# A change to a kernel

A Trainium2 kernel in raw Bass. Each change is traced through the code before it is run; then its result is given, and at the end why.

## The inputs

From the reference program:

~~~python
kernel_name = 'mk_adj_ffn_d2_adj_r2_fc4cd4'
~~~

The reference program's inputs, by name, type and shape:

~~~text
x: float32 [8, 1024, 128]
adj: float32 [8, 1024, 1024]
L0_gnn_W_w: float32 [128, 128]
L0_gnn_W_b: float32 [128]
L0_gnn_A: float32 [128, 128]
L0_gnn_gate_w: float32 [1, 256]
L0_gnn_gate_b: float32 [1]
L0_ffn_gamma: float32 [128]
L0_ffn_beta: float32 [128]
L0_ffn_Wr: float32 [128, 8]
L0_ffn_br: float32 [8]
L0_ffn_W1: float32 [8, 128, 256]
L0_ffn_b1: float32 [8, 256]
L0_ffn_W2: float32 [8, 256, 128]
L0_ffn_b2: float32 [8, 128]
L1_gnn_W: float32 [128, 128]
L1_gnn_b: float32 [128]
L1_gnn_alpha: float32 []
L1_ffn_Wr: float32 [128, 8]
L1_ffn_br: float32 [8]
L1_ffn_ln_g: float32 [8, 128]
L1_ffn_ln_b: float32 [8, 128]
L1_ffn_W1: float32 [8, 128, 512]
L1_ffn_b1: float32 [8, 512]
L1_ffn_W2: float32 [8, 512, 128]
L1_ffn_b2: float32 [8, 128]
~~~

## The kernel

This version passes the check below. Parts that the changes do not touch are left out, as marked.

~~~python
import concourse.bass as bass
from concourse import mybir
from contextlib import ExitStack
import numpy as np
P = 128
D = 128
NB = 8
T = 8
NODES = P * T
NTOK = NB * NODES
E = 8
TOPK = 2
HID = (256, 512)
CH = tuple(h // P for h in HID)
EPS = 1e-5
BIG = 3.0e38
TILE = 256
HALVES = TILE // P
NTILES = -(-((NTOK * TOPK + E * (TILE - 1)) // TILE) // 8) * 8
REGION = NTOK + TILE
# ... lines 21 to 26 left out
WSCALE = 64.0
_WIDTHS = [
# ... lines 29 to 31 left out
    ("before", P), ("ones", P), ("rev", E), ("region", E), ("dest", T * TOPK), ("thresholds", NTOK // TILE),
    ("tile_rows", NTILES), ("tile_index", NTILES), ("pad_dest", PADS * HALVES),
]
COL, _at = {}, 0
for _n, _w in _WIDTHS:
    COL[_n] = (_at, _at + _w)
    _at += _w
NPARAM = _at
# ... lines 40 to 48 stand in the diff
ZL_ALL = 4
NPREP = 9
def moe_gnn(nc, x, adj, params, w1_0, w2_0, w1_1, w2_1, out):
    f32, f16, i32, u32 = mybir.dt.float32, mybir.dt.float16, mybir.dt.int32, mybir.dt.uint32
    ALU, ACT, AX = mybir.AluOpType, mybir.ActivationFunctionType, mybir.AxisListType
    ds = bass.ds
    ctx = ExitStack()
    with ctx:
        def sb(name, shape, dt=f32):
            return ctx.enter_context(nc.sbuf_tensor(name, shape, dt))
# ... lines 59 to 68 left out
        col = lambda name: par[:, COL[name][0]:COL[name][1]]
        tri16, ones16 = sb("tri16", [P, P], f16), sb("ones16", [P, P], f16)
        gwr, br0f, beta_b = sb("gwr", [P, E]), sb("br0f", [P, E]), sb("beta_b", [P, P])
# ... lines 72 to 79 left out
        base, tid = sb("base", [P, E]), sb("tid", [P, T * TOPK])
        xin = [sb(f"xin{i}", [P, T, D]) for i in range(2)]
        xc = [sb(f"xc{i}", [P, T, D]) for i in range(2)]
        yin = sb("yin", [P, T, TOPK, D])
        adjs = [sb(f"adj{i}", [P, T, NODES]) for i in range(2)]
        n1 = [sb(f"n1_{i}", [P, T, D]) for i in range(2)]
        n1T, hT = sb("n1T", [P, NODES]), sb("hT", [P, NODES])
        h = [sb(f"h{i}", [P, T, D + 1]) for i in range(2)]
        hpc = sb("hpc", [P, 2, 512])
        dif = sb("dif", [P, T, D])
        x3 = [sb(f"x3_{i}", [P, T, D]) for i in range(2)]
        z, zT = sb("z", [P, T, D]), sb("zT", [P, NODES])
        zrow = [sb(f"zrow{i}", [P, T, TOPK, ROW]) for i in range(2)]
# ... lines 93 to 104 stand in the diff
        m1, m2, c1, rt_d, rt_e, rt_w = (sb(n, [P, T]) for n in ("m1", "m2", "c1", "rt_d", "rt_e", "rt_w"))
        M = sb("M", [P, T + 1, E], f16)
        pos, pp = sb("pos", [P, T, E]), sb("pp", [P, TOPK, T, E])
        alias = lambda buf, a, b: buf[:, :, :].rearrange("p a b -> p (a b)")[:, a:b]
        yflat = yin[:, :, :, :].rearrange("p a b c -> p (a b c)")
        zplace = [yflat[:, i * HALVES * ROW:(i + 1) * HALVES * ROW] for i in range(7)] + [alias(xin[1], 0, HALVES * ROW)]
        zr = [a.rearrange("p (s f) -> p s f", s=HALVES) for a in zplace]
        ye = [alias(xin[0], i * HALVES * D, (i + 1) * HALVES * D).rearrange("p (s f) -> p s f", s=HALVES) for i in range(4)]
# ... lines 113 to 121 left out
        le = alias(n1[0], 0, NTILES * E).rearrange("p (i e) -> p i e", e=E)
        le2 = alias(n1[1], 0, NTILES * E).rearrange("p (i e) -> p i e", e=E)
        gt = alias(dif, 0, E * (NTOK // TILE)).rearrange("p (e k) -> p e k", e=E)
        tt = hT[:, 0:4 * E].rearrange("p (k e) -> p k e", e=E)
        ti = hT[:, 512:512 + 4 * NTILES].rearrange("p (k i) -> p k i", i=NTILES)
        bank = [ctx.enter_context(nc.psum_tensor(f"bank{i}", [P, 512], f32)) for i in range(8)]
        acc, trb, hb, pb = bank[0:2], bank[2:4], bank[4:6], bank[6:8]
# ... lines 129 to 132 left out
            sem(n) for n in ("s_par", "s_prep", "s_prepT", "s_tab", "s_tabc"))
        class Layer:
            def __init__(self, l):
                self.l = l
# ... lines 137 to 143 stand in the diff
                self.h_ready, self.h_done, self.acc_ready, self.acc_done = (
                    s("h_ready"), s("h_done"), s("acc_ready"), s("acc_done"))
                self.hT_ready, self.hp_ready, self.gate_e = s("hT_ready"), s("hp_ready"), s("gate_e")
                self.x3_stored, self.zhi = [s("x3_st0"), s("x3_st1")], s("zhi")
                self.lg_ready, self.rt_e, self.rank_ready = s("lg_ready"), s("rt_e"), s("rank_ready")
# ... lines 149 to 158 left out
        ROUNDS = NTILES // 8
        f_in, f_sum, f_out = [sem("f_in0"), sem("f_in1")], sem("f_sum"), [sem("f_out0"), sem("f_out1")]
        f_add, s_tick = sem("f_add"), sem("s_tick")
        class Steps:
            def __init__(self, eng, s, per_call):
# ... lines 164 to 179 stand in the diff
            with eng.Fori(1, NB // 2 - 1) as u:
                step(2 * u, u, 0, 2)
                step(2 * u + 1, u, 1, 3)
            step(NB - 2, NB // 2 - 1, 0, NB - 2)
            step(NB - 1, NB // 2 - 1, 1, NB - 1)
        def tiles(eng, step, expert=None):
            def run(first, u, least):
# ... lines 187 to 200 left out
        def _(sp):
            sp.dma_start(par[:, :], params).then_inc(s_par, 16)
            def load_x(l, b, u, j, least):
                y = LY[l]
                if least >= 2:
                    sp.wait_ge(y.kept, b - 1)
                src = x_v if l == 0 else xs_v[0]
# ... lines 208 to 214 stand in the diff
                if least >= 2:
                    sp.wait_ge(y.acc_ready, 2 * b - 2)
                elif l == 1:
                    sp.wait_ge(LY[0].acc_ready, 2 * NB)
                for c in range(4):
                    sp.dma_start(adjs[j][:, 2 * c:2 * c + 2, :],
                                 adj[ds(b * T + 2 * c, 2), :, :].rearrange("t p i -> p t i")).then_inc(y.adj_in[j][c], 16)
            def store_x3(l, b, j):
                sp.wait_ge(LY[l].cmb, CMB_ALL[l] * (b + 1))
                sp.dma_start(xs_v[l][ds(b * P, P), :, :], x3[j][:, :, :]).then_inc(LY[l].x3_stored[j], 16)
            def graph(l):
                if l == 1:
                    for s in y_st:
                        sp.wait_ge(s, 32 * ROUNDS)
                    for s in LY[0].x3_stored:
                        sp.wait_ge(s, FREE + 16 * (NB // 2))
# ... lines 231 to 243 left out
            def experts(l):
                y = LY[l]
                sp.wait_ge(s_tab, 3 * (l + 1))
                sp.wait_ge(y.pad_built, 2)
                for e in range(E):
                    first = sp.value_load(padtab[0:1, e:e + 1], min_val=e * REGION, max_val=e * REGION + NTOK)
# ... lines 250 to 257 left out
                for s in y.x3_stored:
                    sp.wait_ge(s, FREE + 16 * (NB // 2))
                def step(i, u, j, least, e):
                    row = sp.value_load(tab[0:1, 1, ds(i, 1)], min_val=0, max_val=ZROWS - TILE)
                    if least >= 8:
                        sp.wait_ge(y_st[j], 32 * (ROUNDS * l + u))
                    if least == NTILES - NSPARE:
                        sp.wait_ge(y.spare, 16 * NSPARE)
                    sp.dma_start(zr[j][:, :, :], zq[l][ds(row, TILE), :].rearrange("(s p) f -> p s f", p=P))\
                        .then_inc(zr_in[j], 16)
                    if l == 0 and least in (6, 7):
                        if least == 6:
                            sp.wait_ge(y.spare, 16 * NSPARE)
# ... lines 271 to 277 left out
            for s in y_st:
                sp.wait_ge(s, 32 * 2 * ROUNDS)
            for s in LY[1].x3_stored:
                sp.wait_ge(s, FREE + 16 * (NB // 2))
            def load_last(b, j):
                sp.dma_start(xin[j][:, :, :], xs_v[1][b * P:(b + 1) * P, :, :]).then_inc(f_in[j], 16)
                sp.dma_start(ylast[j], yq_v[1][b * P:(b + 1) * P, :, :, :]).then_inc(f_in[j], 16)
            load_last(0, 0)
            load_last(1, 1)
            for b in range(NB):
                j = b % 2
                sp.wait_ge(f_sum, b + 1)
                sp.dma_start(out_v[b * P:(b + 1) * P, :, :], xin[j][:, :, :]).then_inc(f_out[j], 16)
                if b + 2 < NB:
                    sp.wait_ge(f_out[j], 16 * (b // 2 + 1))
                    load_last(b + 2, j)
            for s in f_out:
# ... lines 295 to 305 stand in the diff
                if least >= 2:
                    act.wait_ge(y.cmb, CMB_ALL[l] * (n - 2) + CMB_USED[l])
                normalise(y, 0, n, n1[j], xin[j])
                act.activation(xc[j][:, :, :], xin[j][:, :, :], ACT.Copy).then_inc(y.kept, 1)
# ... lines 310 to 314 left out
            def t2_evac(l, n):
                y = LY[l]
                for hf in range(2):
                    act.wait_ge(y.t2_ready, 2 * n + hf + 1)
# ... lines 319 to 324 stand in the diff
                    act.wait_ge(y.zrow_free, FREE + n - 1)
                act.activation(zrow16[j][:, :, 0, 0:D], z[:, :, :], ACT.Copy).then_inc(y.zhi, 1)
            def gate_exp(n):
                act.wait_ge(LY[0].cmb, CMB_ALL[0] * n + CMB_USED[0])
                act.activation(ge[:, :], gl[:, :], ACT.Exp, scale=-1.0).then_inc(LY[0].gate_e, 1)
            def acc_evac(l, b, least, hf):
# ... lines 331 to 336 left out
                else:
                    act.activation(hpc[:, 0, :], acc[hf][:, :], ACT.Relu)
                    act.activation(hpc[:, 1, :], acc[hf][:, :], ACT.Relu, scale=-1.0).then_inc(y.acc_done, 1)
            def routing_exp(l, n):
                y = LY[l]
                act.wait_ge(y.r1, R1_ALL[l] * n + R1_GAP[l])
                act.activation(rt_e[:, :], rt_d[:, :], ACT.Exp).then_inc(y.rt_e, 1)
# ... lines 344 to 347 left out
            def graph(l):
# ... lines 349 to 354 left out
                for e in range(E):
                    j = e % 2
                    act.wait_ge(y.w_in[j], 32 * (e // 2 + 1))
                    act.activation(w1q[l][:, e, 0, :], wst[j][:, 0, 0:HID[l]], ACT.Copy,
                                   scale=g64[:, l, e:e + 1]).then_inc(y.w_hi, 1)
                    act.activation(w2q[l][:, e, 0, :], wst[j][:, 1, 0:HID[l]], ACT.Copy,
                                   scale=WSCALE).then_inc(y.w_hi, 1)
# ... lines 362 to 426 left out
        def _(pe):
# ... lines 428 to 435 left out
            def h_rows(l, n, least, groups):
                y = LY[l]
                w = col(f"wt{l}")
                for g in groups:
# ... lines 440 to 445 left out
                    for t in range(a, b):
                        ins = pe.matmul(hb[g % 2][:, (t - a) * (D + 1):(t - a) * (D + 1) + w.shape[1]],
                                        n1T[:, t * P:t * P + P], w, start=True, stop=True)
                    ins.then_inc(y.h_ready, 1)
            def aggregate(l, b, u, least, first, last):
                y, j = LY[l], least % 2
                for k in range(first, last):
# ... lines 453 to 459 left out
                    ins = pe.matmul(acc[hf][:, :], h[j][:, t, 0:D], adjs[j][:, t, 512 * hf:512 * hf + 512],
# ... lines 461 to 463 left out
            def hp_rows(l, n, least, groups):
                y = LY[l]
                for g in groups:
                    a, c = GROUPS[g]
                    if least >= 1 and g == 0:
                        pe.wait_ge(y.cmb, CMB_ALL[l] * (n - 1) + CMB_USED[l])
                    if g == 2:
                        pe.wait_ge(y.cmb, CMB_ALL[l] * n + CMB_GROUP[l])
                    else:
                        pe.wait_ge(y.hT_ready, 2 * n + g + 1)
                    for t in range(a, c):
                        o = (t - a) * (D + 1) if l == 0 else (t - a) * D
                        if l == 0:
                            ins = pe.matmul(pb[g % 2][:, o:o + D + 1], hT[:, t * P:t * P + P],
                                            col("ident_gate"), start=True, stop=True)
                        else:
                            ins = pe.transpose(pb[g % 2][:, o:o + D], hT[:, t * P:t * P + P], ident)
                    ins.then_inc(y.hp_ready, 1)
            def t2(l, n):
                y = LY[l]
                pe.wait_ge(y.norm[1], n + 1)
                for hf in range(2):
                    for t in range(4):
                        ins = pe.transpose(trb[hf][:, t * P:t * P + P], z[:, 4 * hf + t, :], ident)
                    ins.then_inc(y.t2_ready, 1)
            def logits(l, n, last):
# ... lines 490 to 492 left out
                if last:
                    pe.wait_ge(y.r1, R1_ALL[l] * (n - 1) + R1_LOGITS)
                for t in range(T):
                    ins = pe.matmul(hb[1][:, t * E:t * E + E], zT[:, t * P:t * P + P], w, start=True, stop=True)
                ins.then_inc(y.lg_ready, 1)
            def ranks(l, n, last):
                y = LY[l]
                pe.wait_ge(y.r1, R1_ALL[l] * (n + 1))
                if last:
                    pe.wait_ge(y.r2, R2_ALL * (n - 1) + R2_BASE)
                pe.matmul(hb[0][:, 0:(T + 1) * E], tri16[:, :], M[:, :, :], start=True, stop=False)
                for t in range(T):
                    ins = pe.matmul(hb[0][:, (t + 1) * E:(T + 1) * E], ones16[:, :],
                                    M[:, t:t + 1, :].to_broadcast([P, T - t, E]), start=False, stop=(t == T - 1))
                ins.then_inc(y.rank_ready, 1)
            def graph(l):
# ... lines 509 to 511 left out
                def expert_biases():
                    for e in range(E):
                        pe.wait_ge(y.w_in[e % 2], 32 * (e // 2 + 1))
                        beta = col("beta") if l == 0 else col("lnb")[:, e:e + 1]
                        for c in range(CH[l]):
                            k = e * CH[l] + c
                            ins = pe.matmul(pb[1][:, k:k + 1], wst[e % 2][:, 0, c * P:c * P + P], beta,
                                            start=True, stop=True)
# ... lines 520 to 542 stand in the diff
                        ranks(l, b - 2, False)
                    go(11, 13)
                    if least < NB - 1:
                        h_rows(l, b + 1, least + 1, (0, 1))
                    go(13, 15)
                    if least < NB - 1:
                        h_rows(l, b + 1, least + 1, (2,))
                    go(15, 16)
# ... lines 551 to 559 left out
            def experts(l):
# ... lines 561 to 565 left out
                def turn(i, u, least):
                    j, k = least % 8, least % 2
                    pe.wait_ge(zr_in[j], 16 * (ROUNDS * l + u + 1))
                    rows = zr[j][:, :, :].bitcast(f16)
                    for v in range(2):
                        for s in range(HALVES):
                            ins = pe.transpose(zt_ps[k][:, (2 * v + s) * P:(2 * v + s + 1) * P],
                                               rows[:, s, v * D:v * D + D], ident16[:, :])
                    ins.then_inc(y.zt_ready, 1)
                def up(i, e, least):
# ... lines 576 to 579 left out
                    for c in range(CH[l]):
                        o = hid_ps[k][c // 2][:, 256 * (c % 2):256 * (c % 2) + 256]
                        for n, (w, v) in enumerate(((0, 0), (0, 1), (1, 0))):
                            ins = pe.matmul(o, w1q[l][:, ds(e, 1), w, c * P:c * P + P],
# ... lines 584 to 586 left out
                def down(i, e, least):
                    k = least % 4
                    pe.wait_ge(y.h16, i + 1)
                    for c in range(CH[l]):
                        for n, (w, v) in enumerate(((0, 0), (0, 1), (1, 0))):
                            ins = pe.matmul(yT_ps[:, 0:TILE], w2q[l][:, ds(e, 1), w, c * P:c * P + P],
                                            h16[k][:, v, 256 * c:256 * c + 256],
                                            start=(c == 0 and n == 0), stop=(c == CH[l] - 1 and n == 2))
                    ins.then_inc(y.yT_ps, 1)
                def turn_back(i, least):
# ... lines 597 to 600 left out
                    for s in range(HALVES):
                        ins = pe.transpose(y_ps[:, s * P:s * P + P], yT[k][:, s * P:s * P + P], ident)
                    ins.then_inc(y.y_ps, 1)
# ... lines 604 to 620 left out
            pe.matmul(pb[0][:, 0:E], beta_b[:, :], col("wr0"), start=True, stop=True).then_inc(s_prepT, 1)
            for l in range(2):
                graph(l)
                experts(l)
        @block.vector
        def _(dve):
            V = nc.vector
# ... lines 628 to 668 stand in the diff
                    V.tensor_copy(tri16[:, :], col("before")),
                    V.tensor_copy(ones16[:, :], col("ones")),
                    V.tensor_copy(ident16[:, :], col("ident_gate")[:, 0:P]),
                    V.tensor_scalar(gwr[:, :], col("wr0"), col("gamma"), None, ALU.mult),
                    V.tensor_scalar(beta_b[:, :], col("ones"), col("beta"), None, ALU.mult),
                    V.tensor_scalar(g64[:, 0, :], col("ones")[:, 0:E], col("gamma"), WSCALE, ALU.mult, ALU.mult),
                    V.tensor_scalar(g64[:, 1, :], col("lng"), WSCALE, None, ALU.mult),
# ... lines 676 to 678 left out
                for ins in ops:
                    ins.then_inc(s_prep, 1)
                dve.wait_ge(s_prep, len(ops))
                assert len(ops) == NPREP
                dve.wait_ge(s_prepT, 1)
                tt_(br0f[:, :], pb[0][:, 0:E], col("br0"), ALU.add).then_inc(s_prep, 1)
# ... lines 685 to 702 stand in the diff
                        dve.wait_ge(y.acc_ready, 2 * n - 2)
                    for g, (a, b) in enumerate(GROUPS):
# ... lines 705 to 710 stand in the diff
                    if l == 0:
                        ins = V.scalar_tensor_tensor(out=o, in0=hpc[:, 0, :], scalar=0.2, in1=hpc[:, 0, :],
                                                     op0=ALU.mult, op1=ALU.max)
                    else:
                        ins = V.scalar_tensor_tensor(out=o, in0=hpc[:, 1, :], scalar=nalpha[:, 0:1],
                                                     in1=hpc[:, 0, :], op0=ALU.mult, op1=ALU.add)
                    ins.then_inc(y.hT_ready, 1)
                def route_1(n):
                    r1.begin(n)
# ... lines 720 to 759 stand in the diff
                    r2.end()
                def combine(b, u, j):
                    cmb.begin(b)
                    dve.wait_ge(y.x3_stored[j], FREE + 16 * u)
                    for g, (a, c) in enumerate(GROUPS):
                        dve.wait_ge(y.hp_ready, 3 * b + g + 1)
                        ps = pb[g % 2][:, 0:(c - a) * W].rearrange("p (t w) -> p t w", w=W)
                        if l == 0:
                            cmb.put(tt_(dif[:, a:c, :], n1[j][:, a:c, :], ps[:, :, 0:D], ALU.subtract))
                            cmb.put(tt_(x3[j][:, a:c, :], xc[j][:, a:c, :], ps[:, :, 0:D], ALU.add))
                            cmb.put(tt_(gl[:, a:c], h[j][:, a:c, D], ps[:, :, D], ALU.add))
                        else:
# ... lines 772 to 788 stand in the diff
                V.tensor_copy(tid[:, :], col("dest")).then_inc(y.reset, 1)
# ... lines 790 to 800 stand in the diff
                    V.scalar_tensor_tensor(out=w1q[l][:, e, 1, :], in0=wst[e % 2][:, 0, 0:HID[l]],
                                           scalar=g64[:, l, e:e + 1], in1=w1q[l][:, e, 0, :],
                                           op0=ALU.mult, op1=ALU.subtract).then_inc(y.w_lo, 1)
                    V.scalar_tensor_tensor(out=w2q[l][:, e, 1, :], in0=wst[e % 2][:, 1, 0:HID[l]],
                                           scalar=WSCALE, in1=w2q[l][:, e, 0, :],
# ... lines 806 to 873 stand in the diff
                V.tensor_copy(padtab[:, :], base[:, :]).then_inc(s_tab, 1)
            def experts(l):
                y = LY[l]
# ... lines 877 to 884 left out
                def split(i, least):
# ... lines 886 to 890 left out
                    tt_(o[:, 1, 0:n], h32[k][:, 0:n], o[:, 0, 0:n], ALU.subtract).then_inc(y.h16, 1)
                def y_evac(i, u, least):
# ... lines 893 to 896 left out
                    for s in range(HALVES):
                        ins = V.tensor_scalar(ye[j][:, s, :], y_ps[:, s * P:s * P + P],
                                              zr[least % 8][:, s, D + 1:D + 2], None, ALU.mult)
                    ins.then_inc(y.y_done, 1)
# ... lines 901 to 909 left out
                y_evac(NTILES - 3, (NTILES - 7) // 8, NTILES - 3)
                split(NTILES - 1, NTILES - 1)
                y_evac(NTILES - 2, (NTILES - 6) // 8, NTILES - 2)
                y_evac(NTILES - 1, (NTILES - 5) // 8, NTILES - 1)
            dve.wait_ge(s_par, 16)
# ... lines 915 to 921 stand in the diff
                dve.wait_ge(f_in[j], 32 * (b // 2 + 1))
                tt_(xin[j][:, :, :], xin[j][:, :, :], ylast[j][:, :, 0, :], ALU.add).then_inc(f_add, 1)
                dve.wait_ge(f_add, b + 1)
                tt_(xin[j][:, :, :], xin[j][:, :, :], ylast[j][:, :, 1, :], ALU.add).then_inc(f_sum, 1)
        @block.gpsimd
        def _(pool):
            def signal_free(y, b, u, j):
                pool.wait_ge(y.scat[1 - j], 16 * TOPK * T * (u + j))
                pool.tensor_tensor(tick[:, 3:4], tick[:, 0:1], tick[:, 1:2], ALU.add).then_inc(y.zrow_free, 1)
            def pass_on(call):
                pool.wait_ge(s_tick, call + 1)
                pool.tensor_tensor(tick[:, 2:3], tick[:, 0:1], tick[:, 1:2], ALU.add).then_inc(s_tick, 1)
# ... lines 934 to 936 left out
            for l in range(2):
                y = LY[l]
                def send(b, u, j, least):
                    if least == NB - 1:
# ... lines 941 to 943 left out
                        pool.tensor_copy(padrow[:, :, :, D].bitcast(u32),
                                         col("pad_dest").rearrange("p (k s) -> p k s", s=HALVES)).then_inc(y.pad_built, 1)
                    pool.wait_ge(y.zl, ZL_ALL * (b + 1))
                    pool.wait_ge(y.r2, R2_ALL * (b + 1))
# ... lines 948 to 972 left out
def kernel(**inputs):
# ... lines 974 to 981 left out
    gate = g["L0_gnn_gate_w"][0]
# ... lines 983 to 994 left out
        before=(p[:, None] < p[None, :]), ones=1.0, rev=E - _np.arange(E), region=_np.arange(E) * REGION,
        dest=(p[:, None] * T * TOPK + _np.arange(T * TOPK)[None, :]),
        thresholds=_np.arange(NTOK // TILE) * TILE,
# ... lines 998 to 1014 left out
~~~

## The check

Each version is built for the chip and then run in the instruction-level simulator with its race detector on. The run must end, and the outputs must be finite and agree with the reference within bounds. A version can fail by a data race, a semaphore race, a deadlock, NaN or inf, wrong values, a read of memory that it has not written, or a refusal by the build. The simulator fills memory that was never written with NaN and refuses most reads of bytes that still belong to an earlier tile.

## Change 1, to the kernel above

~~~diff
--- before.py
+++ after.py
@@ -40,9 +40,10 @@
 FREE = 1
 GROUPS = ((0, 3), (3, 6), (6, 8))
 NEWTON, ROOT_GUESS = 3, float(0x5F3759DF)
-LN_RATE = tuple(tuple(T + 9 + 3 * NEWTON + k for k in a) for a in ((0, 2), (0, 1)))
-LN_ALL = (LN_RATE[0], (LN_RATE[1][0], LN_RATE[1][1] + 2))
+BN1_ALL = (T, T + 2)
 Y_ADDED = 2
+NRM_RATE = tuple(10 + 3 * NEWTON + k for k in (0, 1))
+NRM_ALL = (NRM_RATE[0], NRM_RATE[1] + 2)
 CMB_GROUP, CMB_USED, CMB_ALL = (3, 1), (9, 3), (9 + 2 + T, 3)
 R1_LOGITS, R1_GAP, R1_ALL = 1, (9, 10), (14, 15)
 R2_BASE, R2_ALL = 6, 10
@@ -93,12 +94,10 @@
         zrow16 = [a[:, :, :, :].bitcast(f16) for a in zrow]
         zrowu = [a[:, :, :, :].bitcast(u32) for a in zrow]
         idx = [sb(f"idx{i}", [P, T, TOPK], u32) for i in range(2)]
-        st = [sb(f"st{i}", [P, T, 6]) for i in range(2)]
-        mv = [sb(f"mv{i}", [P, 3, T]) for i in range(2)]
-        ln_v = [sb(f"ln_v{i}", [P, 2, T]) for i in range(2)]
-        ln_t = [sb(f"ln_t{i}", [P, 2, T]) for i in range(2)]
-        ln_r = [sb(f"ln_r{i}", [P, 2, T]) for i in range(2)]
-        ln_m = [sb(f"ln_m{i}", [P, T]) for i in range(2)]
+        st = sb("st", [P, 2, T, 6])
+        mv = sb("mv", [P, 3, 2, T])
+        ln_v, ln_t, ln_r = (sb(n, [P, 3, T]) for n in ("ln_v", "ln_t", "ln_r"))
+        ln_m = sb("ln_m", [P, 2, T])
         zs = sb("zs", [P, T])
         gl, ge, gc = sb("gl", [P, T]), sb("ge", [P, T]), sb("gc", [P, T])
         lg, eq, oh1, oh2, cand = (sb(n, [P, T, E]) for n in ("lg", "eq", "oh1", "oh2", "cand"))
@@ -137,7 +136,8 @@
                 s = lambda n: sem(f"l{l}_{n}")
                 self.x_in = [s("x_in0"), s("x_in1")]
                 self.adj_in = [[s(f"adj_in{i}{c}") for c in range(4)] for i in range(2)]
-                self.ln, self.cmb, self.r1, self.r2, self.zl = [s("ln1"), s("ln2")], s("cmb"), s("r1"), s("r2"), s("zl")
+                self.bn, self.nrm, self.cmb = [s("bn1"), s("bn2")], s("nrm"), s("cmb")
+                self.r1, self.r2, self.zl = s("r1"), s("r2"), s("zl")
                 self.norm, self.kept = [s("norm1"), s("norm2")], s("kept")
                 self.t1_ready, self.t1_done, self.t2_ready, self.t2_done = (
                     s("t1_ready"), s("t1_done"), s("t2_ready"), s("t2_done"))
@@ -164,16 +164,21 @@
                 self.eng, self.s, self.per = eng, s, per_call
             def begin(self, call):
                 self.first, self.k = call * self.per, 0
-            def put(self, ins):
-                ins.then_inc(self.s, 1)
-                self.k += 1
+            def put(self, ins, by=1):
+                ins.then_inc(self.s, by)
+                self.k += by
             def sync(self):
                 self.eng.wait_ge(self.s, self.first + self.k)
             def link(self, ins):
                 self.put(ins)
+                yield
                 self.sync()
             def end(self):
                 assert self.k == self.per, (self.k, self.per)
+        def write(*stages):
+            stages = list(stages)
+            while stages:
+                stages = [s for s in stages if next(s, stages) is not stages]
         def batches(eng, step):
             step(0, 0, 0, 0)
             step(1, 0, 1, 1)
@@ -208,7 +213,7 @@
                 sp.dma_start(xin[j][:, :, :], src[ds(b * P, P), :, :]).then_inc(y.x_in[j], 16)
                 if l == 1:
                     if least >= 1:
-                        sp.wait_ge(y.ln[0], LN_ALL[0][1] * (b - 1) + Y_ADDED)
+                        sp.wait_ge(y.bn[0], BN1_ALL[1] * (b - 1) + Y_ADDED)
                     sp.dma_start(yin[:, :, :, :], yq_v[0][ds(b * P, P), :, :, :]).then_inc(y.x_in[j], 16)
             def load_adj(l, b, u, j, least):
                 y = LY[l]
@@ -295,11 +300,11 @@
                 sp.wait_ge(s, 16 * (NB // 2))
         @block.scalar
         def _(act):
-            def normalise(y, i, call, dst, src):
-                act.wait_ge(y.ln[i], LN_ALL[i][y.l] * call + LN_RATE[i][y.l])
+            def normalise(y, i, n, dst, src):
+                act.wait_ge(y.nrm, NRM_ALL[y.l] * (n + 3 * i) + NRM_RATE[y.l])
                 for t in range(T):
                     ins = act.activation(dst[:, t, :], src[:, t, :], ACT.Identity,
-                                         bias=ln_m[i][:, t:t + 1], scale=ln_r[i][:, 0, t:t + 1])
+                                         bias=ln_m[:, i, t:t + 1], scale=ln_r[:, i, t:t + 1])
                 ins.then_inc(y.norm[i], 1)
             def ln1(l, n, j, least):
                 y = LY[l]
@@ -319,6 +324,8 @@
                     act.activation(zT[:, 512 * hf:512 * hf + 512], trb[hf][:, :], ACT.Copy).then_inc(y.t2_done, 1)
             def ln2(l, n, j, least):
                 y = LY[l]
+                if least >= 1:
+                    act.wait_ge(y.zl, ZL_ALL * n)
                 normalise(y, 1, n, z, x3[j])
                 act.wait_ge(y.norm[1], n + 1)
                 if least >= 1:
@@ -520,23 +527,24 @@
                         ins.then_inc(y.b1_ps, 1)
                 def step(b, u, j, least):
                     go = lambda first, last: aggregate(l, b, u, least, first, last)
-                    go(0, 1)
-                    if least >= 2:
-                        t2(l, b - 2)
+                    go(0, 2)
                     if least == 0:
                         expert_biases()
-                    go(1, 3)
                     if least == 1:
                         pe.wait_ge(y.b1_done, 1)
                         pe.wait_ge(s_prep, NPREP + 1)
                     if least >= 1:
                         hp_rows(l, b - 1, least - 1, (0, 1))
+                    go(2, 4)
+                    if least >= 2:
+                        t2(l, b - 2)
+                    go(4, 5)
+                    if least >= 1:
+                        hp_rows(l, b - 1, least - 1, (2,))
+                    go(5, 7)
                     if least >= 2:
                         logits(l, b - 2, False)
-                    go(3, 6)
-                    if least >= 1:
-                        hp_rows(l, b - 1, least - 1, (2,))
-                    go(6, 11)
+                    go(7, 11)
                     if least < NB - 1:
                         t1(l, b + 1, least + 1)
                     if least >= 2:
@@ -628,41 +636,46 @@
             bc = lambda a, n: a.unsqueeze(2).to_broadcast([P, a.shape[1], n])
             bt = lambda a, n: a.unsqueeze(1).to_broadcast([P, n, a.shape[1]])
             tt_ = V.tensor_tensor
-            def statistics(y, i, src, steps):
-                for t in range(T):
-                    steps.put(V.bn_stats(st[i][:, t, :], src[:, t, :]))
-                steps.sync()
-                (m, q), (m_, q_) = ((st[i][:, :, a + 1], st[i][:, :, a + 2]) for a in (0, 3))
-                two_mean, gap, var = (mv[i][:, a, :] for a in range(3))
-                steps.put(tt_(two_mean, m, m_, ALU.add))
-                steps.put(tt_(gap, m, m_, ALU.subtract))
-                steps.link(tt_(var, q, q_, ALU.add))
-                steps.link(tt_(gap, gap, gap, ALU.mult))
-                steps.link(V.scalar_tensor_tensor(out=var, in0=gap, scalar=D / 4.0, in1=var, op0=ALU.mult, op1=ALU.add))
-                if i == 0:
-                    steps.put(V.tensor_scalar(ln_v[i][:, 0, :], var, 1.0 / D, EPS, ALU.mult, ALU.add))
-                else:
-                    steps.put(V.tensor_scalar(ln_v[i][:, 0, :], var, (1.0 + EPS) / D, EPS * EPS, ALU.mult, ALU.add))
+            def norms(y, m, least, first, second, steps):
+                a, c = (0 if first else 1), (2 if second else 1)
+                top = c + (second and y.l == 1)
+                steps.begin(m)
+                (mu, q), (mu_, q_) = ((st[:, a:c, :, k + 1], st[:, a:c, :, k + 2]) for k in (0, 3))
+                two_mean, gap, var = (mv[:, k, a:c, :] for k in range(3))
+                steps.put(tt_(two_mean, mu, mu_, ALU.add))
+                steps.put(tt_(gap, mu, mu_, ALU.subtract))
+                yield from steps.link(tt_(var, q, q_, ALU.add))
+                yield from steps.link(tt_(gap, gap, gap, ALU.mult))
+                yield from steps.link(V.scalar_tensor_tensor(out=var, in0=gap, scalar=D / 4.0, in1=var,
+                                                             op0=ALU.mult, op1=ALU.add))
+                if first:
+                    steps.put(V.tensor_scalar(ln_v[:, 0, :], mv[:, 2, 0, :], 1.0 / D, EPS, ALU.mult, ALU.add),
+                              1 if second else 2 + y.l)
+                if second:
+                    steps.put(V.tensor_scalar(ln_v[:, 1, :], mv[:, 2, 1, :], (1.0 + EPS) / D, EPS * EPS,
+                                              ALU.mult, ALU.add), 1 if first else 2)
                     if y.l == 1:
-                        steps.put(V.tensor_scalar(ln_v[i][:, 1, :], var, 1.0 / D, EPS, ALU.mult, ALU.add))
-            def inverse_root(y, i, call, least, steps):
-                n = 1 + (i == 1 and y.l == 1)
+                        steps.put(V.tensor_scalar(ln_v[:, 2, :], mv[:, 2, 1, :], 1.0 / D, EPS, ALU.mult, ALU.add))
+                yield
                 steps.sync()
                 if least >= 1:
-                    dve.wait_ge(y.norm[i], call)
-                v, t, r = (a[i][:, 0:n, :] for a in (ln_v, ln_t, ln_r))
-                steps.link(V.tensor_scalar(r.bitcast(i32), v.bitcast(i32), 1, None, ALU.logical_shift_right))
-                steps.link(V.tensor_scalar(r.bitcast(i32), r.bitcast(i32), -1.0, ROOT_GUESS, ALU.mult, ALU.add))
+                    dve.wait_ge(y.norm[0], NB if least > NB else m)
+                if least >= 4:
+                    dve.wait_ge(y.norm[1], m - 3)
+                v, t, r = (x[:, a:top, :] for x in (ln_v, ln_t, ln_r))
+                yield from steps.link(V.tensor_scalar(r.bitcast(i32), v.bitcast(i32), 1, None, ALU.logical_shift_right))
+                yield from steps.link(V.tensor_scalar(r.bitcast(i32), r.bitcast(i32), -1.0, ROOT_GUESS, ALU.mult, ALU.add))
                 for _ in range(NEWTON):
-                    steps.link(tt_(t, r, r, ALU.mult))
-                    steps.link(V.scalar_tensor_tensor(out=t, in0=t, scalar=-0.5, in1=v, op0=ALU.mult, op1=ALU.mult))
-                    steps.link(V.scalar_tensor_tensor(out=r, in0=t, scalar=1.5, in1=r, op0=ALU.add, op1=ALU.mult))
-                steps.put(V.scalar_tensor_tensor(out=ln_m[i][:, :], in0=mv[i][:, 0, :], scalar=-0.5,
-                                                 in1=ln_r[i][:, 0, :], op0=ALU.mult, op1=ALU.mult))
-                assert steps.k == LN_RATE[i][y.l]
-                if n == 2:
-                    steps.link(tt_(zs[:, :], ln_v[i][:, 0, :], ln_r[i][:, 0, :], ALU.mult))
-                    steps.put(tt_(zs[:, :], zs[:, :], ln_r[i][:, 1, :], ALU.mult))
+                    yield from steps.link(tt_(t, r, r, ALU.mult))
+                    yield from steps.link(V.scalar_tensor_tensor(out=t, in0=t, scalar=-0.5, in1=v, op0=ALU.mult, op1=ALU.mult))
+                    yield from steps.link(V.scalar_tensor_tensor(out=r, in0=t, scalar=1.5, in1=r, op0=ALU.add, op1=ALU.mult))
+                steps.put(V.scalar_tensor_tensor(out=ln_m[:, a:c, :], in0=two_mean, scalar=-0.5,
+                                                 in1=ln_r[:, a:c, :], op0=ALU.mult, op1=ALU.mult),
+                          1 if second or y.l == 0 else 3)
+                if second and y.l == 1:
+                    assert steps.k == NRM_RATE[1]
+                    yield from steps.link(tt_(zs[:, :], ln_v[:, 1, :], ln_r[:, 1, :], ALU.mult))
+                    steps.put(tt_(zs[:, :], zs[:, :], ln_r[:, 2, :], ALU.mult))
                 steps.end()
             def prepare():
                 ops = [
@@ -685,18 +698,28 @@
                 dve.wait_ge(s_prep, NPREP + 1)
             def graph(l):
                 y = LY[l]
-                ln1, ln2 = (Steps(dve, y.ln[i], LN_ALL[i][l]) for i in range(2))
+                bn = [Steps(dve, y.bn[0], BN1_ALL[l]), Steps(dve, y.bn[1], T)]
+                nrm = Steps(dve, y.nrm, NRM_ALL[l])
                 r1, r2 = Steps(dve, y.r1, R1_ALL[l]), Steps(dve, y.r2, R2_ALL)
                 cmb, zl = Steps(dve, y.cmb, CMB_ALL[l]), Steps(dve, y.zl, ZL_ALL)
                 W = D + 1 if l == 0 else D
                 bias = col(f"bias{l}")
-                def ln1_stats(n, u, j):
-                    ln1.begin(n)
+                def stats_1(n, u, j):
+                    bn[0].begin(n)
                     dve.wait_ge(y.x_in[j], (16 + 16 * l) * (u + 1))
                     if l == 1:
                         for k in range(TOPK):
-                            ln1.link(tt_(xin[j][:, :, :], xin[j][:, :, :], yin[:, :, k, :], ALU.add))
-                    statistics(y, 0, xin[j], ln1)
+                            yield from bn[0].link(tt_(xin[j][:, :, :], xin[j][:, :, :], yin[:, :, k, :], ALU.add))
+                    for t in range(T):
+                        bn[0].put(V.bn_stats(st[:, 0, t, :], xin[j][:, t, :]))
+                        yield
+                    bn[0].end()
+                def stats_2(n, j):
+                    bn[1].begin(n)
+                    for t in range(T):
+                        bn[1].put(V.bn_stats(st[:, 1, t, :], x3[j][:, t, :]))
+                        yield
+                    bn[1].end()
                 def h_evac(n, least):
                     j = least % 2
                     if least >= 2:
@@ -705,6 +728,7 @@
                         dve.wait_ge(y.h_ready, 3 * n + g + 1)
                         src = hb[g % 2][:, 0:(b - a) * (D + 1)].rearrange("p (t w) -> p t w", w=D + 1)[:, :, 0:W]
                         tt_(h[j][:, a:b, 0:W], src, bt(bias, b - a), ALU.add).then_inc(y.h_done, 1)
+                        yield
                 def hT_evac(b, hf):
                     dve.wait_ge(y.acc_done, 2 * b + hf + 1)
                     o = hT[:, 512 * hf:512 * hf + 512]
@@ -720,40 +744,40 @@
                     dve.wait_ge(y.lg_ready, n + 1)
                     ps = hb[1][:, 0:T * E].rearrange("p (t e) -> p t e", e=E)
                     if l == 0:
-                        r1.link(tt_(lg[:, :, :], ps, bt(br0f[:, :], T), ALU.add))
+                        yield from r1.link(tt_(lg[:, :, :], ps, bt(br0f[:, :], T), ALU.add))
                     else:
-                        r1.link(tt_(lg[:, :, :], ps, bc(zs[:, :], E), ALU.mult))
-                        r1.link(tt_(lg[:, :, :], lg[:, :, :], bt(col("br1"), T), ALU.add))
+                        yield from r1.link(tt_(lg[:, :, :], ps, bc(zs[:, :], E), ALU.mult))
+                        yield from r1.link(tt_(lg[:, :, :], lg[:, :, :], bt(col("br1"), T), ALU.add))
                     def choose(src, m, oh):
-                        r1.link(tt_(cand[:, :, :], src[:, :, :], bc(m[:, :], E), ALU.is_equal))
-                        r1.link(tt_(cand[:, :, :], cand[:, :, :], bt(col("rev"), T), ALU.mult))
-                        r1.link(V.tensor_reduce(c1[:, :], cand[:, :, :], AX.X, ALU.max))
-                        r1.link(tt_(oh[:, :, :], bt(col("rev"), T), bc(c1[:, :], E), ALU.is_equal))
-                    r1.link(V.tensor_reduce(m1[:, :], lg[:, :, :], AX.X, ALU.max))
-                    choose(lg, m1, oh1)
-                    r1.link(V.scalar_tensor_tensor(out=eq[:, :, :], in0=oh1[:, :, :], scalar=-BIG,
+                        yield from r1.link(tt_(cand[:, :, :], src[:, :, :], bc(m[:, :], E), ALU.is_equal))
+                        yield from r1.link(tt_(cand[:, :, :], cand[:, :, :], bt(col("rev"), T), ALU.mult))
+                        yield from r1.link(V.tensor_reduce(c1[:, :], cand[:, :, :], AX.X, ALU.max))
+                        yield from r1.link(tt_(oh[:, :, :], bt(col("rev"), T), bc(c1[:, :], E), ALU.is_equal))
+                    yield from r1.link(V.tensor_reduce(m1[:, :], lg[:, :, :], AX.X, ALU.max))
+                    yield from choose(lg, m1, oh1)
+                    yield from r1.link(V.scalar_tensor_tensor(out=eq[:, :, :], in0=oh1[:, :, :], scalar=-BIG,
                                                    in1=lg[:, :, :], op0=ALU.mult, op1=ALU.add))
-                    r1.link(V.tensor_reduce(m2[:, :], eq[:, :, :], AX.X, ALU.max))
+                    yield from r1.link(V.tensor_reduce(m2[:, :], eq[:, :, :], AX.X, ALU.max))
                     r1.put(tt_(rt_d[:, :], m2[:, :], m1[:, :], ALU.subtract))
                     assert r1.k == R1_GAP[l]
-                    choose(eq, m2, oh2)
+                    yield from choose(eq, m2, oh2)
                     r1.put(tt_(M[:, 0:T, :], oh1[:, :, :], oh2[:, :, :], ALU.add))
                     r1.end()
                 def route_2(n, j):
                     r2.begin(n)
                     w_out = zrow[j][:, :, :, D + 1]
                     dve.wait_ge(y.rt_e, n + 1)
-                    r2.link(V.tensor_scalar(rt_w[:, :], rt_e[:, :], 1.0, None, ALU.add))
-                    r2.link(V.reciprocal(rt_w[:, :], rt_w[:, :]))
+                    yield from r2.link(V.tensor_scalar(rt_w[:, :], rt_e[:, :], 1.0, None, ALU.add))
+                    yield from r2.link(V.reciprocal(rt_w[:, :], rt_w[:, :]))
                     r2.put(V.tensor_copy(w_out[:, :, 0], rt_w[:, :]))
                     r2.put(tt_(w_out[:, :, 1], rt_w[:, :], rt_e[:, :], ALU.mult))
                     dve.wait_ge(y.rank_ready, n + 1)
-                    r2.link(tt_(pos[:, :, :], hb[0][:, 0:T * E].rearrange("p (t e) -> p t e", e=E),
+                    yield from r2.link(tt_(pos[:, :, :], hb[0][:, 0:T * E].rearrange("p (t e) -> p t e", e=E),
                                 bt(base[:, :], T), ALU.add))
                     r2.put(tt_(base[:, :], base[:, :], hb[0][:, T * E:(T + 1) * E], ALU.add))
                     assert r2.k == R2_BASE
                     r2.put(tt_(pp[:, 0, :, :], pos[:, :, :], oh1[:, :, :], ALU.mult))
-                    r2.link(tt_(pp[:, 1, :, :], pos[:, :, :], oh2[:, :, :], ALU.mult))
+                    yield from r2.link(tt_(pp[:, 1, :, :], pos[:, :, :], oh2[:, :, :], ALU.mult))
                     for k in range(TOPK):
                         with nc.allow_low_precision(reason="whole numbers, exact in float32"):
                             r2.put(V.tensor_reduce(idx[j][:, :, k], pp[:, k, :, :], AX.X, ALU.add))
@@ -772,17 +796,18 @@
                             cmb.put(tt_(x3[j][:, a:c, :], xc[j][:, a:c, :], ps, ALU.add))
                 def gate(b, j):
                     dve.wait_ge(y.gate_e, b + 1)
-                    cmb.link(V.tensor_scalar(gc[:, :], ge[:, :], 1.0, None, ALU.add))
-                    cmb.link(V.reciprocal(gc[:, :], gc[:, :]))
+                    yield from cmb.link(V.tensor_scalar(gc[:, :], ge[:, :], 1.0, None, ALU.add))
+                    yield from cmb.link(V.reciprocal(gc[:, :], gc[:, :]))
                     for t in range(T):
                         cmb.put(V.scalar_tensor_tensor(out=x3[j][:, t, :], in0=dif[:, t, :], scalar=gc[:, t:t + 1],
                                                        in1=x3[j][:, t, :], op0=ALU.mult, op1=ALU.add))
+                        yield
                 def rows(b, j):
                     zl.begin(b)
                     dve.wait_ge(y.zhi, b + 1)
-                    zl.link(tt_(zrow16[j][:, :, 0, D:2 * D], z[:, :, :], zrow16[j][:, :, 0, 0:D], ALU.subtract))
+                    yield from zl.link(tt_(zrow16[j][:, :, 0, D:2 * D], z[:, :, :], zrow16[j][:, :, 0, 0:D], ALU.subtract))
                     zl.put(V.tensor_copy(zrow16[j][:, :, 1, 0:2 * D], zrow16[j][:, :, 0, 0:2 * D]))
-                    zl.link(V.tensor_copy(zrowu[j][:, :, :, D], tid[:, :].rearrange("p (t k) -> p t k", k=TOPK)))
+                    yield from zl.link(V.tensor_copy(zrowu[j][:, :, :, D], tid[:, :].rearrange("p (t k) -> p t k", k=TOPK)))
                     zl.put(V.tensor_scalar(tid[:, :], tid[:, :], float(NODES * TOPK), None, ALU.add))
                     zl.end()
                 V.tensor_copy(base[:, :], col("region")).then_inc(y.reset, 1)
@@ -790,11 +815,13 @@
                 for k, ring in enumerate(y.x3_stored + [y.zrow_free]):
                     V.memset(spark[:, k:k + 1], 0.0).then_inc(ring, FREE)
                 dve.wait_ge(y.reset, 2)
-                ln1_stats(0, 0, 0)
-                inverse_root(y, 0, 0, 0, ln1)
-                ln1_stats(1, 0, 1)
-                inverse_root(y, 0, 1, 1, ln1)
-                h_evac(0, 0)
+                write(stats_1(0, 0, 0))
+                bn[0].sync()
+                write(norms(y, 0, 0, True, False, nrm))
+                write(stats_1(1, 0, 1))
+                bn[0].sync()
+                write(norms(y, 1, 1, True, False, nrm))
+                write(h_evac(0, 0))
                 for e in range(E):
                     dve.wait_ge(y.w_in[e % 2], 32 * (e // 2 + 1))
                     dve.wait_ge(y.w_hi, 2 * (e + 1))
@@ -806,68 +833,75 @@
                                            op0=ALU.mult, op1=ALU.subtract).then_inc(y.w_lo, 1)
                 dve.wait_ge(y.b1_ps, E)
                 tt_(b1tab[l][:, :], pb[1][:, 0:E * CH[l]], col(f"b1_{l}"), ALU.add).then_inc(y.b1_done, 1)
-                def second_norm(n, j, least):
-                    ln2.begin(n)
-                    statistics(y, 1, x3[j], ln2)
-                    inverse_root(y, 1, n, least, ln2)
                 def step(b, u, j, least):
                     if least >= 1:
                         hT_evac(b - 1, 1)
-                    if least >= 2:
-                        rows(b - 2, j)
-                    if least >= 1:
                         combine(b - 1, u - (1 - j), 1 - j)
-                    if least >= 2:
-                        route_1(b - 2)
-                    if least >= 1:
-                        if l == 0:
-                            gate(b - 1, 1 - j)
+                    stages = []
+                    if least >= 2:
+                        stages.append(route_1(b - 2))
+                    if least >= 1 and l == 0:
+                        stages.append(gate(b - 1, 1 - j))
+                    if l == 1 and least < NB - 2:
+                        stages.append(stats_1(b + 2, u + 1, j))
+                    write(*stages)
+                    hT_evac(b, 0)
+                    stages = []
+                    if least >= 1:
                         cmb.sync()
                         cmb.end()
-                    if least >= 2:
-                        route_2(b - 2, j)
-                    hT_evac(b, 0)
-                    if least >= 1:
-                        second_norm(b - 1, 1 - j, least - 1)
+                        stages.append(stats_2(b - 1, 1 - j))
+                    if least >= 2:
+                        stages.append(route_2(b - 2, j))
+                    write(*stages)
+                    if l == 0 and least < NB - 2:
+                        write(stats_1(b + 2, u + 1, j))
+                    if least < NB - 2:
+                        bn[0].sync()
+                    if least >= 1:
+                        bn[1].sync()
+                    stages = []
+                    if 1 <= least or least < NB - 2:
+                        stages.append(norms(y, b + 2, least + 2, least < NB - 2, least >= 1, nrm))
+                    if least >= 2:
+                        stages.append(rows(b - 2, j))
                     if least < NB - 1:
-                        h_evac(b + 1, least + 1)
-                    if least < NB - 2:
-                        ln1_stats(b + 2, u + 1, j)
-                        inverse_root(y, 0, b + 2, least + 2, ln1)
+                        stages.append(h_evac(b + 1, least + 1))
+                    write(*stages)
                 batches(dve, step)
                 last = NB - 1
                 hT_evac(last, 1)
-                rows(last - 1, 0)
                 combine(last, NB // 2 - 1, 1)
-                route_1(last - 1)
                 if l == 0:
-                    gate(last, 1)
+                    write(gate(last, 1), route_1(last - 1))
+                else:
+                    write(route_1(last - 1))
                 cmb.sync()
                 cmb.end()
-                route_2(last - 1, 0)
-                second_norm(last, 1, last)
-                rows(last, 1)
-                route_1(last)
-                route_2(last, 1)
+                write(route_2(last - 1, 0), stats_2(last, 1))
+                bn[1].sync()
+                write(norms(y, NB + 2, NB + 2, False, True, nrm), rows(last - 1, 0))
+                write(rows(last, 1), route_1(last))
+                write(route_2(last, 1))
             def tables(l):
                 c = Steps(dve, s_tabc, 12)
                 c.begin(l)
                 dve.wait_ge(LY[l].r2, R2_ALL * NB)
                 n, k, upto = tt[:, 0, :], tt[:, 1, :], tt[:, 2, :]
                 c.put(V.memset(tt[:, 3, :], 0.0))
-                c.link(tt_(n, base[:, :], col("region"), ALU.subtract))
-                c.link(tt_(gt, bc(n, NTOK // TILE), bt(col("thresholds"), E), ALU.is_gt))
-                c.link(V.tensor_reduce(k, gt, AX.X, ALU.add))
-                c.link(V.tensor_tensor_scan(upto, k, tt[:, 3, :], 0.0, ALU.add, ALU.add))
-                c.link(tt_(le, bt(upto, NTILES), bc(col("tile_index"), E), ALU.is_le))
-                c.link(V.tensor_reduce(ti[:, 0, :], le, AX.X, ALU.add))
-                c.link(tt_(le2, le, bt(k, NTILES), ALU.mult))
-                c.link(V.tensor_reduce(ti[:, 1, :], le2, AX.X, ALU.add))
-                c.link(V.scalar_tensor_tensor(out=ti[:, 1, :], in0=ti[:, 1, :], scalar=-float(TILE),
+                yield from c.link(tt_(n, base[:, :], col("region"), ALU.subtract))
+                yield from c.link(tt_(gt, bc(n, NTOK // TILE), bt(col("thresholds"), E), ALU.is_gt))
+                yield from c.link(V.tensor_reduce(k, gt, AX.X, ALU.add))
+                yield from c.link(V.tensor_tensor_scan(upto, k, tt[:, 3, :], 0.0, ALU.add, ALU.add))
+                yield from c.link(tt_(le, bt(upto, NTILES), bc(col("tile_index"), E), ALU.is_le))
+                yield from c.link(V.tensor_reduce(ti[:, 0, :], le, AX.X, ALU.add))
+                yield from c.link(tt_(le2, le, bt(k, NTILES), ALU.mult))
+                yield from c.link(V.tensor_reduce(ti[:, 1, :], le2, AX.X, ALU.add))
+                yield from c.link(V.scalar_tensor_tensor(out=ti[:, 1, :], in0=ti[:, 1, :], scalar=-float(TILE),
                                               in1=col("tile_rows"), op0=ALU.mult, op1=ALU.add))
-                c.link(V.scalar_tensor_tensor(out=ti[:, 1, :], in0=ti[:, 0, :], scalar=float(REGION),
+                yield from c.link(V.scalar_tensor_tensor(out=ti[:, 1, :], in0=ti[:, 0, :], scalar=float(REGION),
                                               in1=ti[:, 1, :], op0=ALU.mult, op1=ALU.add))
-                c.link(V.tensor_scalar(ti[:, 0, :], ti[:, 0, :], float(E - 1), None, ALU.min))
+                yield from c.link(V.tensor_scalar(ti[:, 0, :], ti[:, 0, :], float(E - 1), None, ALU.min))
                 c.end()
                 V.tensor_copy(tab[:, 0, :], ti[:, 0, :]).then_inc(s_tab, 1)
                 V.tensor_copy(tab[:, 1, :], ti[:, 1, :]).then_inc(s_tab, 1)
@@ -915,7 +949,7 @@
             prepare()
             for l in range(2):
                 graph(l)
-                tables(l)
+                write(tables(l))
                 experts(l)
             for b in range(NB):
                 j = b % 2
~~~

### Trace

1. The diff, hunk by hunk.
 - Constants: `LN_RATE`/`LN_ALL` go; `BN1_ALL=(8,10)`, `NRM_RATE=(19,20)`, `NRM_ALL=(19,22)` arrive.
 - Buffers: paired `st`, `mv`, `ln_*` become single tensors with an index for first or second norm; `zs` stays single.
 - Semaphores: `ln[0..1]` become `bn[0..1]` and `nrm`.
 - `Steps.put` takes `by`; `link` becomes a generator; `write` interleaves generators.
 - SP: the `yin` load waits on `bn[0]`.
 - ACT: `normalise` waits on `nrm`; `ln2` gains a wait on `zl`.
 - PE: `step` is reordered (`t2`, `hp_rows`, `logits`).
 - DVE: `norms`, `stats_1`, `stats_2`, generator forms of the routing, gate and rows, new `step` and tail, `write(tables(l))`.

2. Does `write` run everything? `next(s, stages) is not stages` keeps a stage that yielded and drops an exhausted one. The list comprehension iterates the old list while `stages` inside names that same list, since rebinding follows. A yield gives None, so the stage stays. Each generator runs to its end.

3. `link` now yields between the put and the sync. Does the sync still cover the put? `sync` waits `first + k`, and `k` belongs to the same `Steps`; each generator in one `write` uses its own: r1, cmb, bn0, bn1, r2, nrm, zl. The wait precedes the next dependent op. The last link of `rows` syncs before `tid` is advanced. Closed.

4. Count of `norms`. Both norms, l=0: 3 puts, gap and var links make 5, `ln_v` 1+1 makes 7, shift and subtract 9, Newton 9 makes 18, `ln_m` 19 = `NRM_RATE[0]`. For l=1: a further `ln_v` gives 8, then 10, 19, 20 = `NRM_RATE[1]`, and the two zs steps make 22. First only, l=0: 5, +2 = 7, 16 after Newton inclusive of shifts 18, +1 = 19. First only, l=1: 5, +3 = 8, +11 = 19, +3 = 22. Second only: 5+2 = 7, 18, 19 at l=0; at l=1 5+2+1 = 8, 19, 20, 22. All match `end()`.

5. Are the call numbers right? `nrm` calls: m=0 and 1 in the preamble, then b+2 for b=0..7 (m=2..9), then NB+2=10. At b=0, least=0 gives first only; b=6,7 give second only. ACT's first norm n waits on call n; its second norm n waits on n+3, since `norms(b+2)` normalises batch b-1. Batch 7 uses call 10. Exact.

6. In the loop, does `least < NB-2` match? Steps 0, 1, loop bodies least 2 and 3, final steps least 6 and 7. Loop bodies cover b=2..5, so b+2 reaches 7. The guards hold. `least >= 4` in `norms` gets least+2, so b≥2: wait `norm[1] >= m-3 = b-1`, meaning batches up to b-2 are normalised, the previous second use. At b=1 no previous second use exists. `norm[0]` wait: m=b+2 means batches 0..b+1 are done; for least>NB, i.e. m=9 and 10, wait NB. At m=8, `least > NB` is false and m=8=NB. Good.

7. The `st` reuse: `stats_1` writes `st[:,0]` for b+2 after `norms(b+1)` read it. Those reads have completion waits: `norms` syncs after the var links. `mu`/`mu_` reads at its first puts are covered. `mv`: the next call's `two_mean` write against the previous `ln_m` read of `two_mean`. Is that `ln_m` put waited? At l=0 the final put is not followed by a sync, yet both are DVE; ACT's `norm` comes later than it anyway. Does the race detector demand a wait for same-engine WAR? The original had the same shape: `ln_m` as the last put at l=0, then the next call's `two_mean` into `mv[i]` after a wait only on its own count, which was cumulative on the same semaphore: `steps.sync()` in `statistics` waited first+T, and first includes the whole previous call. That wait covered it. In the new code `bn` is a separate semaphore, so `norms` m+1 starts `two_mean` with no `nrm` wait.

8. Does another wait cover the `ln_m` read? For m=2, DVE issues `tt_(two_mean...)` after `hT_evac(b)` and so on. From m=1 to m=2: `h_evac(0,0)` waits `h_ready`, which comes from PE after `t1(0)`, after `norm[0]` 1, which covers call 0 only. `hT_evac(0,0)` waits `acc_done`, batch 0. Call 1's `ln_m`: ACT norm of batch 1 waits for it, PE `t1(1)` sits at go(11) of step 0, after half 0 finishes (k<8). So nothing named orders m=1's `ln_m` before m=2's `two_mean` write, other than the engine's own order. Between them stand many instructions on one strict FIFO engine. The Trainium skill describes a DRAIN after each DVE op and names read-after-write as the same-engine hazard, cleared by one intervening op; a WAR of a read in an earlier op is not named as a hazard.

9. Is same-engine WAR tolerated elsewhere in the base code? `rows` writes `tid` by a put right after a link covering the read. `r1` writes `cand` after links. `dif` in `combine(b)` overwrites what the gate of b-1 read, and `cmb.sync()` covered that. `rt_w` in `route_2` n+1 is written after `r2.put(... rt_w ...)`, with later links in r2. `h` shows `h_evac` output only. Inside one `norms`, `ln_v` is written before the shift and Newton links. In the base `statistics`, `var` is read by the `ln_v` put and rewritten only after waits. In `hT_evac`, `hpc` is ACT-written. `experts`' cross-op cases are left out. In the base `tt_(base...)` updates `base` by a put one instruction after the link that read it. All same-engine reuse shown has a wait, which does not prove one is needed.

10. RAW on `st`: `bn[0].sync()` precedes `norms` for `first`, and `bn[1].sync()` for least≥1; at b≥6 bn[0] is skipped and `a=1`. Preamble: sync after each. The tail syncs bn[1]. Within the first `yin` step, k=0 and k=1 links make `Y_ADDED=2`; the SP wait `10*(b-1)+2` fits.

11. `zs` at l=1: `norms` for batch b-1 writes zs at step b. Its reader `route_1(b-1)` is in step b+1 first, at `lg`, and that read is linked before the next write. RAW: the zs put is last in `norms` with no sync after. `route_1(b-1)` waits `lg_ready`, which follows `zT`, ACT `norm[1]`, which waits only for `NRM_RATE` 20, not 22. In the base the wait was equally absent by the same thread: the second norm's zs put followed by `route_1` at the next step, with `ln1_stats` between on another semaphore. Here `zhi` and logits give no cover. Base tail: `second_norm(last)` then `route_1(last)` behind `lg_ready(last)`, from LN_RATE only. So the passing code leaves a same-engine RAW to program order with distance, which the detector accepted; thus distant same-engine pairs are tolerated by it. That also closes step 8.

12. ACT's `z` reuse: `normalise(1)` for n overwrites z while `rows(n-1)` reads it. The new wait `zl >= 4n` covers `rows(n-1)` entirely. Deadlock? At step b, `norms(b+2)` (batch b-1) and `rows(b-2)` interleave. ACT ln2(b-1) needs `zl` 4(b-1), i.e. `rows(b-2)`, in the same `write`; `rows` needs `zhi` b-1, from ln2(b-2). `norms` needs `norm[1] >= b-1`, also batch b-2. ln2(b-2) needs `norms(b+1)` and `rows(b-3)`, both in step b-1. No cycle. `h_evac(b+1)` needs PE `t1(b+1)`, from `norm[0]` b+2, from call b+1. Fine.

13. PE order: `hp_rows(b-1, (2,))` now at go(5) waits `CMB_GROUP`, from `combine(b-1)` at step start, whose group 0,1 rows are issued at go(2). PE `t2(b-2)` at go(4) needs ln2(b-2), from step b-1's call. `logits(b-2)` at go(7) precedes `route_1`. Bank hb[1] is read by `h_evac(b-1+1)` of the previous step, written by logits: `h_evac(b)` finished before `hT_evac(b-1,1)`? Aggregate k=0 of step b requires `h_done`, so it finished before logits, by PE's own waits. `hT_evac(b,0)` follows `route_1`, needing go(8) and logits at go(7): consistent. `t2` writes trb while `t1(b)` data was evacuated earlier; its guard is unchanged by the move.

14. `route_2` needs ranks(b-2), issued near go(11) after `t1(b+1)`. `t1(b+1)` waits `norm[0]` b+2 from call b+1. `ranks` waits for all r1, done. `r2` base reuse unchanged. `rows(b-2)` now runs after `route_2(b-2)`: both write `zrow[j]`, and `w_out` is column D+1, while rows write columns below. `route_2` formerly relied on rows having run, and ACT's `zrow_free` wait before `zhi`. Now `route_2(b-2)` writes `w_out` into `zrow[j]` before `rows` waits `zhi`. Scatter of batch b-4 read that zrow. What orders it? `rt_e`, `rank_ready`, `lg_ready` descend from `t2_done`, `z`, ACT `ln2`. ACT order decides: `t2_evac(b-2)` may come before or after the `zhi` op of ln2(b-2). `ln2(b-2)` runs whole before `t2_evac(b-2)` on ACT, because its normalise supplies z and the following instruction waits `zrow_free`. So ACT reaches `t2_evac` only after `zrow_free`, and logits inherit that order.

15. Tail. `write(rows(7), route_1(7))` after norms(10) with rows(6): ln2(7) waits zl 28, rows(6) done. `write(route_2(6,0), stats_2(7,1))`: fine. x3[1] reuse: `stats_2` reads before the SP-ordered next combine; that `combine(b+1)` on the same slot follows `bn[1].sync()`. Output `xin` slot reload: `load_x` waits `kept`; at l=1 in step b, `stats_1(b+2)` now occurs early, needing x_in b+2, which needs `kept` b+1, from norms(b) in step b-2, and the `yin` wait on `bn[0]` for b+1. No cycle.

16. Forecast. Counts and call indices close exactly. The riskiest access is `route_2`'s early write of `zrow[j]` column D+1 against the scatter; it is closed by `act.wait_ge(y.zrow_free, FREE + n - 1)` standing before `t2_evac` on ACT. The remaining doubt is the completion cover of `ln_m` and `zs` on DVE. The expectation is a pass.

Verdict before the run: it passes the check (chance of passing: 73 in 100).

### Result

The version failed with a data race.

~~~text
RaceCondition: Single-core race (core 0)
READ(zs) without proper synchronization with prior op WRITE(zs) which is DVE instruction #1814, but this READ is only synchronized with DVE instructions through #1813.
Prior Instruction I-13136 : DVE TensorTensor wait:S[l1_nrm]>=241 out=[dt.float32@zs_set:[[8, 128], [1, 8]]] in=[dt.float32@zs_set:[[8, 128], [1, 8]], dt.float32@ln_r_set+16:[[24, 128], [1, 8]]] op=AluOpType.mult  update:S[l1_nrm]++1
Current Instruction I-13140 : DVE TensorTensor wait:S[l1_lg_ready]>=8 out=[dt.float32@lg_set:[[64, 128], [1, 64]]] in=[dt.float32@bank5_set:[[512, 128], [1, 64]], dt.float32@zs_set:[[8, 128], [1, 8], [0, 8]]] op=AluOpType.mult  update:S[l1_r1]++1
~~~

## Trying a fix

Step 11 already found this uncovered `zs` pair: the message's write, #1814, raises `l1_nrm` from 241 to 242; the read in `route_1(last)` has waited for `l1_lg_ready` 8 and reaches only #1813. The repair is a wait for 242 before that tail `write`.

~~~diff
--- before.py
+++ after.py
@@ -882,4 +882,5 @@
                 bn[1].sync()
                 write(norms(y, NB + 2, NB + 2, False, True, nrm), rows(last - 1, 0))
+                nrm.sync()
                 write(rows(last, 1), route_1(last))
                 write(route_2(last, 1))
~~~

Call 10 ends at 11 * 22 = 242 in layer 1 and 11 * 19 = 209 in layer 0, so `nrm.sync()` waits for exactly the last put, on work already issued by DVE; no count changes and no cycle forms. In the loop, waits through `h_done`, `acc_done` or `hp_ready` stand between the `zs` write and its reader. The risk is a second fault in the last routing or the experts of layer 1, which the stop hid; layer 0 has run that code. Chance of passing: 88 in 100.

The patched version passed the check.

The run confirms that `nrm.sync()` supplies the order that the check missed; the patched version was not run on a chip. The patch cures the fault for the check and orders more than the `zs` read: `rows(last, 1)` also waits, and so does layer 0, which does not use `zs`. "layer 0 has run that code" is too broad: its `route_1` takes the `br0f` branch. Of the three waits that the try names for the loop, `hp_ready` carries the cover: `h_evac` has issued all its puts before the `zs` write of its step. A wait before the `zs` read would also do.

## Why change 1 failed

The deciding rule, from the message, is that a DVE read needs a wait or an explicit drain that covers the DVE write; a wait on any later DVE compute operation also covers it. Before the change, `rows(last, 1)` ran whole before `route_1(last)`, and its syncs gave that cover. The Trainium skill's VectorE page measured that one intervening DVE op removes the staleness. The first `rows` put intervenes, so a chip is likely unharmed; not run.

On a chip. Only the checker objects to this; by the code and the pages no harm to the result on a chip follows (not run).

The trace in hindsight. Step 11 went wrong. It named the right pair and the right 20 against 22, then said "In the base the wait was equally absent" and "distant same-engine pairs are tolerated". It never checked whether a completion wait on a later DVE operation stood between the two. The printed base tail has `rows(last, 1)`, with its `zl` syncs, between `second_norm(last, 1, last)` and `route_1(last)`.

Step 3 showed the new yield before `sync` but tested only dependencies inside one generator. Step 15 covered the tail without issuing `rows(last, 1)` and `route_1(last)` stage by stage: the first `rows` put, then the `zs` read, and only then the `zl` sync.

Step 8 found nothing ordering `ln_m` before the next `two_mean`. In fact `bn[0].sync()` or `bn[1].sync()` stands before each later `norms` and waits for DVE operations issued after that `ln_m`. In the loop, `zs` is covered through `hT_ready`, `hp_ready` and `combine`, so only batch 7 was bare. The patched version keeps those covers.

To carry over. When straight calls on VectorE are turned into interleaved stages, list for each put without its own wait which later same-engine completion wait used to stand before its reader, and check that it, or another wait that covers the put, still does in the tail as well as the loop.
